# A change to a kernel

A Trainium2 kernel in Tile. Each change is traced through the code before it is run; then its result is given, and at the end why.

## The inputs

From the reference program:

~~~python
kernel_name = 'mk_sandwich_d1_jaxref_r8_55a8c5'
~~~

The reference program's inputs, by name, type and shape:

~~~text
L0_attn_x: float32 [4, 1024, 256]
L0_attn_W_qkv: float32 [8192, 256]
L0_attn_W_z: float32 [4096, 256]
L0_attn_W_b: float32 [32, 256]
L0_attn_W_a: float32 [32, 256]
L0_attn_W_out: float32 [256, 4096]
L0_attn_conv_w: float32 [8192, 4]
L0_attn_dt_bias: float32 [32]
L0_attn_A_log: float32 [32]
L0_attn_norm_w: float32 [128]
L0_ffn_lut: float32 [16]
L0_ffn_gate_idx: int32 [688, 256]
L0_ffn_up_idx: int32 [688, 256]
L0_ffn_down_idx: int32 [256, 688]
~~~

## The kernel

This version passes the check below. Parts that the changes do not touch are left out, as marked.

~~~python
from contextlib import ExitStack
from heapq import heapify, heappop, heappush
from itertools import chain
import concourse.bass as bass
import concourse.tile as tile
from concourse import mybir
from concourse._compat import with_exitstack
F32 = mybir.dt.float32
I32 = mybir.dt.int32
AF = mybir.ActivationFunctionType
ALU = mybir.AluOpType
P = 128
B, S, HID = 4, 1024, 256
NK, NV, D = 16, 32, 128
KCONV = 4
H = KCONV - 1
KEY, VAL = NK * D, NV * D
NT = B * S
NTILE = NT // P
KC = HID // P
HG = 4
NG = NV // HG
MG = HG // 2
C = 64
NPAIR = B // 2
NCH = S // C
BT = 2 * C
SB = 8
NSB = NTILE // SB
BS = 32
INTER, NLUT = 688, 16
LN_EPS, RMS_EPS, NRM2_MIN = 1e-5, 1e-6, 1e-24
LOG1P_SERIES = 1 / 64
BIG = 1e30
PIECE = 344
END = object()
OUT_LAG = 5
COMPUTE = {
# ... lines 39 to 43 left out
I_TILES = [(i, min(P, INTER - i)) for i in range(0, INTER, P)]
def bc(ap, shape):
    return ap.to_broadcast(shape)
@with_exitstack
# ... lines 48 to 64 left out
):
    nc = tc.nc
    V, A, G_, T_ = nc.vector, nc.scalar, nc.gpsimd, nc.tensor
    const = ctx.enter_context(tc.tile_pool(name="const", bufs=1))
    big = ctx.enter_context(tc.tile_pool(name="big", bufs=1))
    dram = ctx.enter_context(tc.tile_pool(name="dram", bufs=1, space=bass.MemoryType.DRAM))
    psum = ctx.enter_context(tc.tile_pool(name="psum", bufs=4, space=bass.MemoryType.PSUM))
    psum2 = ctx.enter_context(tc.tile_pool(name="psum2", bufs=2, space=bass.MemoryType.PSUM))
    def bank(name):
        return psum.tile([P, 512], F32, tag="ps", name=name)
    def two_banks(name):
        return psum2.tile([P, 2, 512], F32, tag="pp", name=name)
    def filled(name, val, cols=P):
        t = const.tile([P, cols], F32, name=name)
        G_.memset(t, val)
        return t
    def select(t, base, mult, pattern, op=ALU.is_ge):
        G_.affine_select(
            out=t, in_=t, compare_op=op, fill=0.0, base=base, pattern=pattern, channel_multiplier=mult
        )
    ones = filled("ones", 1.0, BS)
    ident = filled("ident", 1.0)
    select(ident, 0, 1, [[-1, P]], ALU.is_equal)
    triu = filled("triu", 1.0)
    select(triu, 0, -1, [[1, P]])
    G_.memset(triu[0:C, C:P], 0.0)
    slow = filled("slow", 1.0)
    select(slow, -1, 1, [[-1, P]])
    G_.memset(slow[C:P, 0:C], 0.0)
    triuc = const.tile([P, C], F32, name="triuc")
    for ab in range(2):
        half = slice(ab * C, (ab + 1) * C)
        G_.tensor_copy(triuc[half, :], triu[half, half])
    rsqrt = filled("rsqrt", -0.5, 1)
    above = const.tile([P, C], F32, name="above")
    G_.tensor_scalar(above, triuc, -1.0, BIG, ALU.add, ALU.mult)
    cw = const.tile([P, (2 * KEY + VAL) // P, KCONV], F32, name="cw")
    nc.sync.dma_start(cw, convw)
    nw = const.tile([P, 1], F32, name="nw")
    nc.sync.dma_start(nw, normw)
    lutb = const.tile([P, NLUT], F32, name="lutb")
    nc.sync.dma_start(lutb, lut.to_broadcast([P, NLUT]))
    xnT = big.tile([P, KC, B, H + S], F32, name="xnT")
    G_.memset(xnT[:, :, :, 0:H], 0.0)
    def by_rows(ps, rhs, ti):
        n, p = divmod(ti, NPAIR)
        for kc in range(KC):
            for ab in range(2):
                T_.matmul(
                    ps[ab * C : (ab + 1) * C, :],
                    lhsT=xnT[:, kc, 2 * p + ab, H + n * C : H + (n + 1) * C],
                    rhs=rhs(kc),
                    start=kc == 0,
                    stop=kc == KC - 1,
                )
    wgu_d = dram.tile([2, HID, INTER], F32, name="wgu_d")
    wd_d = dram.tile([INTER, HID], F32, name="wd_d")
    acc_d = dram.tile([NTILE, P, HID], F32, name="acc_d")
    DK = 6 * NTILE * HG
    dk_d = dram.tile([NG, P, DK], F32, name="dk_d")
    rows_d = dram.tile([NG, 2, NTILE * HG, C], F32, name="rows_d")
    def rows_of(t, n0, n, p, ab):
        r = (2 * p + ab) * S + n0 * C
        return t[r : r + n * C, :].rearrange("(n t) d -> t n d", t=C)
    def tile_rows(xt, p, ab):
        return xt.rearrange("q (n p) d -> q n p d", p=NPAIR)[ab * C : (ab + 1) * C, :, p, :]
    def layer_norm_stats(pool, src, n, tag):
        mv = pool.tile([P, n, 2], F32, tag=f"mv{tag}", name=f"mv{tag}")
        for i in range(n):
            st = pool.tile([P, 6], F32, tag=f"st{tag}", name=f"st{tag}")
            V.bn_stats(st, src(i))
            V.bn_aggr(mv[:, i, :], st)
        r = pool.tile([P, n], F32, tag=f"r{tag}", name=f"r{tag}")
        G_.tensor_scalar_add(r, mv[:, :, 1], LN_EPS)
        G_.tensor_tensor(r, r, bc(rsqrt, [P, n]), ALU.pow)
        return mv, r
    def normed_to(dst, src, mv, r, i):
        V.tensor_scalar(dst, src, mv[:, i, 0:1], r[:, i : i + 1], ALU.subtract, ALU.mult)
    def transposed(dst, srcs):
        for kc in range(KC):
            pt = bank("pt")
            for i, src in enumerate(srcs):
                T_.transpose(pt[:, i * P : (i + 1) * P], src[:, kc * P : (kc + 1) * P], ident)
            to = dst(kc)
            A.copy(to, pt if len(to.shape) == 2 else pt.rearrange("p (n b t) -> p n b t", n=2, b=B))
    with tc.tile_pool(name="pre", bufs=2) as pre, tc.tile_pool(name="gates", bufs=1) as gp:
        wb = gp.tile([P, KC, 2 * NV], F32, name="wb")
        nc.sync.dma_start(wb, wba.rearrange("(c p) n -> p c n", p=P))
        dtr = gp.tile([P, NV], F32, name="dtr")
        nc.sync.dma_start(dtr, dtb.to_broadcast([P, NV]))
        nea = gp.tile([P, NV], F32, name="nea")
        nc.sync.dma_start(nea, alog.to_broadcast([P, NV]))
        ba = gp.tile([P, NTILE, 2 * NV], F32, name="ba")
        sel = []
        for ab in range(2):
            rows = gp.tile([P, P], F32, name=f"sel{ab}")
            G_.memset(rows, 0.0)
            G_.memset(rows[ab * C : (ab + 1) * C, :], 1.0)
            sel.append(rows)
        for s in range(NSB):
            xt = pre.tile([P, SB, HID], F32, name="xt")
            for p in range(NPAIR):
                for ab in range(2):
                    nc.sync.dma_start(tile_rows(xt, p, ab), rows_of(x, 4 * s, 4, p, ab))
            mv, r = layer_norm_stats(pre, lambda i: xt[:, i, :], SB, "a")
            for i in range(SB):
                normed_to(xt[:, i, :], xt[:, i, :], mv, r, i)
            for h in range(2):
                at = H + (4 * s + 2 * h) * C
                transposed(
                    lambda kc: xnT[:, kc, :, at : at + BT].rearrange("p b (n t) -> p n b t", n=2),
                    [xt[:, 4 * h + i, :] for i in range(4)],
                )
            pg = bank("pg")
            for i in range(SB):
                by_rows(pg[:, i * 64 : (i + 1) * 64], lambda kc: wb[:, kc, :], s * SB + i)
            A.copy(ba[:, s * SB : (s + 1) * SB, :], pg.rearrange("p (t n) -> p t n", n=64))
        full = [P, NTILE, NV]
        gl = gp.tile(full, F32, name="gl")
        beta = gp.tile(full, F32, name="beta")
        A.activation(beta, ba[:, :, 0:NV], AF.Sigmoid)
        A.activation(nea, nea, AF.Exp)
        V.tensor_scalar_mul(nea, nea, -1.0)
        y = gp.tile(full, F32, name="y")
        u = gp.tile(full, F32, name="u")
        w = gp.tile(full, F32, name="w")
        d = gp.tile(full, F32, name="d")
        l = gp.tile(full, F32, name="l")
        V.tensor_tensor(y, ba[:, :, NV:], bc(dtr.unsqueeze(1), full), ALU.add)
        A.activation(u, y, AF.Abs)
        A.activation(u, u, AF.Exp, scale=-1.0)
        V.tensor_scalar_add(w, u, 1.0)
        A.activation(l, w, AF.Ln)
        V.tensor_scalar(d, w, -1.0, LOG1P_SERIES / 2, ALU.add, ALU.max)
        V.reciprocal(d, d)
        V.tensor_mul(l, l, d)
        V.tensor_mul(l, l, u)
        V.tensor_scalar(w, u, -1 / 4, 1 / 3, ALU.mult, ALU.add)
        V.tensor_mul(w, w, u)
        V.scalar_tensor_tensor(w, w, -1 / 2, u, ALU.add, ALU.mult)
        V.scalar_tensor_tensor(w, w, 1.0, u, ALU.add, ALU.mult)
        V.tensor_sub(l, l, w)
        V.scalar_tensor_tensor(l, u, LOG1P_SERIES, l, ALU.is_gt, ALU.mult)
        V.tensor_add(l, l, w)
        V.tensor_scalar_max(y, y, 0.0)
        V.tensor_add(y, y, l)
        V.tensor_tensor(gl, y, bc(nea.unsqueeze(1), full), ALU.mult)
        nth = NTILE * HG
        for g in range(NG):
            hs = slice(g * HG, (g + 1) * HG)
            dk = pre.tile([P, DK], F32, tag="dk", name="dk")
            ps = bank("pgate")
            for i, lhs in enumerate((triu, slow)):
                T_.matmul(ps[:, i * nth : (i + 1) * nth], lhsT=lhs, rhs=gl[:, :, hs], start=True, stop=True)
            A.activation(dk[:, 0 : 2 * nth], ps[:, 0 : 2 * nth], AF.Exp)
            V.tensor_copy(dk[:, 2 * nth : 3 * nth], ps[:, 0:nth])
            ps = bank("pgate")
            for ab in range(2):
                T_.matmul(
                    ps[:, ab * nth : (ab + 1) * nth], lhsT=sel[ab], rhs=gl[:, :, hs], start=True, stop=True
                )
            el = dk[:, 4 * nth : 6 * nth].rearrange("p (t a h) -> p a t h", a=2, h=HG)
            A.activation(el, ps[:, 0 : 2 * nth].rearrange("p (a t h) -> p a t h", a=2, h=HG), AF.Exp)
            V.tensor_copy(dk[:, 3 * nth : 4 * nth].rearrange("p (t h) -> p t h", h=HG), beta[:, :, hs])
            ps = bank("prow")
            T_.transpose(ps[:, :P], dk[:, 2 * nth : 3 * nth], ident)
            rows = pre.tile([P, P], F32, tag="rows", name="rows")
            A.copy(rows, ps[:, :P])
            for ab in range(2):
                nc.sync.dma_start(rows_d[g, ab], rows[:, ab * C : (ab + 1) * C])
            nc.sync.dma_start(dk_d[g], dk)
    def lut_pieces(pool):
        jobs = []
        for n, idx in ((0, gidx), (1, uidx)):
            for r in range(KC):
                for h in range(INTER // PIECE):
                    rows, cols = slice(r * P, (r + 1) * P), slice(h * PIECE, (h + 1) * PIECE)
                    jobs.append((idx[rows, cols], wgu_d[n, rows, cols], P, PIECE))
        for r, n in I_TILES:
            jobs.append((didx[r : r + n, :], wd_d[r : r + n, :], n, HID))
        for src, dst, n, cols in jobs:
            ix = pool.tile([P, PIECE], I32, tag="lx", name="lx")
            w = pool.tile([P, PIECE], F32, tag="lw", name="lw")
            nc.sync.dma_start(ix[:n, :cols], src)
            for e in range(NLUT):
                t = pool.tile([P, PIECE], F32, tag="lt", name="lt") if e else None
                o = t if e else w
                G_.tensor_scalar(
                    o[:n, :cols], ix[:n, :cols], float(e), lutb[:n, e : e + 1], ALU.is_equal, ALU.mult
                )
                if e:
                    G_.tensor_add(w[:n, :cols], w[:n, :cols], t[:n, :cols])
                yield
            nc.sync.dma_start(dst, w[:n, :cols])
    with ExitStack() as main:
        w1 = main.enter_context(tc.tile_pool(name="w1", bufs=1))
        w2 = main.enter_context(tc.tile_pool(name="w2", bufs=2))
        sc = main.enter_context(tc.tile_pool(name="sc", bufs=1))
        sd = main.enter_context(tc.tile_pool(name="sd", bufs=5, space=bass.MemoryType.DRAM))
        pieces = lut_pieces(sc)
        def t4(name, bufs=1):
            return sc.tile([P, HG, P], F32, tag=name, name=name, bufs=bufs)
        h4 = [P, HG, P]
        def as4(ps):
            return ps.rearrange("p (h i) -> p h i", h=HG)
        NZ = 3
        zeroed = {}
        for name in ("ue", "ae"):
            zeroed[name] = [w1.tile(h4, F32, tag=f"{name}{i}", name=name) for i in range(NZ)]
            for t in zeroed[name]:
                G_.memset(t, 0.0)
        NQ = SB * HG * 2 // 4
        pads = [w1.tile([P, NQ, P], F32, tag=f"pad{i}", name="pad") for i in range(2)]
        for t in pads:
            G_.memset(t, 0.0)
        states = [w1.tile([P, 2, HG, P], F32, tag=f"S{p}", name="S") for p in range(NPAIR)]
        wsrc = wqkv.rearrange("(c p) (n i) -> p c n i", p=P, i=P)
        w_qk, w_v, w_z, w_o, dks = {}, {}, {}, {}, {}
        def load_qk(g):
            wq = w1.tile([P, KC, 2 * MG, P], F32, tag="wq", name="wq")
            for j, at in enumerate((MG * g, NK + MG * g)):
                for kc in range(KC):
                    nc.sync.dma_start(wq[:, kc, MG * j : MG * (j + 1), :], wsrc[:, kc, at : at + MG, :])
            w_qk[g] = wq
            dk = w2.tile([P, DK], F32, tag="dkm", name="dkm")
            nc.sync.dma_start(dk, dk_d[g])
            nth = NTILE * HG
            views = [dk[:, i * nth : (i + 1) * nth].rearrange("p (t h) -> p t h", h=HG) for i in range(4)]
            views.append(dk[:, 4 * nth :].rearrange("p (t a h) -> p t a h", a=2, h=HG))
            dks[g] = views
        def load_v(g):
            wv = w1.tile([P, KC, HG, P], F32, tag="wv", name="wv")
            at = 2 * NK + HG * g
            for kc in range(KC):
                nc.sync.dma_start(wv[:, kc, :, :], wsrc[:, kc, at : at + HG, :])
            w_v[g] = wv
        def load_z(g):
            rows = slice(g * HG * P, (g + 1) * HG * P)
            wzs = w1.tile([P, KC, HG * P], F32, tag="wzs", name="wzs")
            nc.sync.dma_start(wzs, wz[:, rows].rearrange("(c p) n -> p c n", p=P))
            w_z[g] = wzs
        def load_o(g):
            rows = slice(g * HG * P, (g + 1) * HG * P)
            wo = w1.tile([P, HG, HID], F32, tag="wo", name="wo")
            nc.sync.dma_start(wo, wout[rows, :].rearrange("(h p) n -> p h n", p=P))
            G_.tensor_scalar_mul(wo, wo, nw)
            w_o[g] = wo
        class Super:
            def __init__(self, n):
                self.g, self.s = divmod(n, NSB)
                self.t0 = self.s * SB
                self.first = self.s == 0
                self.last = self.s == NSB - 1
                self.qk, self.qku, self.vt, self.cores, self.rr, self.exp = {}, {}, {}, {}, {}, {}
        supers = [Super(n) for n in range(NG * NSB)]
        def channel(k, blk, n, far):
            last = k.last and blk == 1
            if n < 2 * MG:
                m, j = divmod(n, 2)
                if n == 0:
                    k.qk[blk] = [
                        w1.tile([P, 2, NPAIR, 2, 2, C], F32, tag=f"qk{i}", name=f"qk{i}", bufs=2)
                        for i in range(MG)
                    ]
                    if blk == 0:
                        k.qkd = sd.tile([SB, P, MG, 2, 2 * C], F32, tag="qkd", name="qkd")
                    if k.g not in w_qk:
                        load_qk(k.g)
                wt = w_qk[k.g][:, :, MG * j + m, :]
                ch = (NK if j else 0) + MG * k.g + m
                dst = k.qk[blk][m][:, :, :, 1 - j, :, :]
            else:
                h = n - 2 * MG
                if h == 0:
                    k.vt[blk] = [
                        w1.tile([P, 512], F32, tag="vt", name="vt", bufs=2 * HG) for _ in range(HG)
                    ]
                    if k.g not in w_v:
                        load_v(k.g)
                wt = w_v[k.g][:, :, h, :]
                ch = 2 * NK + HG * k.g + h
                dst = k.vt[blk][h].rearrange("p (n q a t) -> p n q a t", n=2, q=NPAIR, a=2)
            ps = two_banks("pp").rearrange("p q (a t) -> p (q a) t", a=2)
            c0 = (k.t0 // NPAIR + 2 * blk) * C
            for p in range(NPAIR):
                for kc in range(KC):
                    T_.matmul(
                        ps[:, 2 * p : 2 * p + 2, : H + BT],
                        lhsT=wt[:, kc, :],
                        rhs=xnT[:, kc, 2 * p : 2 * p + 2, c0 : c0 + H + BT],
                        start=kc == 0,
                        stop=kc == KC - 1,
                    )
            if last and k.g + 1 < NG:
                if n == 2 * MG - 1:
                    load_qk(k.g + 1)
                if n == 2 * MG + HG - 1:
                    load_v(k.g + 1)
            cv = sc.tile([P, B, BT], F32, tag="cv", name="cv", bufs=3)
            A.activation(cv, ps[:, :, H : H + BT], AF.Copy, scale=cw[:, ch, H : H + 1])
            yield far
            for i in reversed(range(H)):
                V.scalar_tensor_tensor(cv, ps[:, :, i : i + BT], cw[:, ch, i : i + 1], cv, ALU.mult, ALU.add)
                if i == H - 1:
                    yield 1
            yield 2
            A.activation(dst, cv.rearrange("p (q a) (n t) -> p n q a t", a=2, n=2), AF.Silu)
            if n < 2 * MG:
                nc.sync.dma_start(
                    k.qkd[4 * blk : 4 * blk + 4, :, m, 1 - j, :].rearrange("u p t -> p u t"),
                    dst.rearrange("p n q a t -> p (n q) (a t)"),
                )
        def norms(k, blk):
            if blk == 0:
                k.n2 = w2.tile([P, SB, MG, 2], F32, tag="n2", name="n2", bufs=5)
                k.cc = w2.tile([P, SB, HG], F32, tag="cc", name="cc", bufs=5)
                k.ncd = w2.tile([P, SB, HG], F32, tag="ncd", name="ncd", bufs=5)
                k.ms = w2.tile([P, SB, HG], F32, tag="ms", name="ms", bufs=5)
                k.ltd = sd.tile([P, SB, HG, C], F32, tag="ltd", name="ltd")
                k.atd = sd.tile([P, SB, HG, C], F32, tag="atd", name="atd")
                k.vd, k.vtd = (sd.tile([P, BS, BS], F32, tag=f"vd{i}", name="vd") for i in range(2))
                k.nd = sd.tile([P, NQ, BS], F32, tag="nd", name="nd")
            us = slice(4 * blk, 4 * blk + 4)
            squares = []
            for m in range(MG):
                for j in range(2):
                    src = k.qk[blk][m][:, :, :, j, :, :].rearrange("p n q a t -> p (n q) (a t)")
                    sq = sc.tile([P, 4, P], F32, tag="sq", name="sq", bufs=4)
                    A.activation(sq, src, AF.Square)
                    squares.append(sq)
                yield
            ps = bank("pn")
            for q, sq in enumerate(squares):
                T_.matmul(
                    ps[q * BS : (q + 1) * BS, :],
                    lhsT=ones,
                    rhs=sq.rearrange("p i t -> p (i t)"),
                    start=True,
                    stop=True,
                )
            nT = sc.tile([P, 4, P], F32, tag="sq", name="nT", bufs=4)
# ... lines 406 to 416 left out
            rk = w2.tile([P, 4, MG], F32, tag="rk", name="rk")
# ... lines 418 to 428 left out
        def roots(k):
            k.nnk = w2.tile([P, SB, MG], F32, tag="nnk", name="nnk", bufs=5)
            A.activation(k.nnk, k.n2[:, :, :, 0], AF.Sqrt)
            A.mul(k.nnk, k.nnk, -1.0)
            yield
        def scores(k, blk):
# ... lines 435 to 437 left out
            for u0 in us:
                th = (k.t0 + u0) * HG
                dc = sc.tile(sh, F32, tag="dc", name="dc", bufs=2)
# ... lines 441 to 457 left out
            for n, (u0, dc) in enumerate(zip(us, dcs)):
# ... lines 459 to 473 left out
                for name, j, dst in (("lT", 0, k.ltd), ("aT", 1, k.atd)):
                    o = sc.tile(sh, F32, tag=name, name=name)
# ... lines 476 to 482 left out
        def invert(k):
            lb = sc.tile([P, BS, BS], F32, tag="lb", name="lb")
# ... lines 485 to 488 left out
            v = sc.tile([P, BS, BS], F32, tag="v", name="v")
            G_.memset(v, 0.0)
            G_.memset(v.rearrange("p c i -> p (c i)")[:, :: BS + 1], 1.0)
            yield
            for j in range(BS - 1):
                w = BS - 1 - j
                sh = [P, j + 1, w]
                t = sc.tile([P, BS * BS // 4], F32, tag="rank1", name="rank1", bufs=2)
                t = t[:, : (j + 1) * w].rearrange("p (c i) -> p c i", i=w)
                V.tensor_tensor(t, bc(v[:, 0 : j + 1, j : j + 1], sh), bc(lb[:, j : j + 1, j + 1 :], sh), ALU.mult)
                V.tensor_tensor(v[:, 0 : j + 1, j + 1 :], v[:, 0 : j + 1, j + 1 :], t, ALU.subtract)
                if j < BS - 2:
                    yield
            nc.sync.dma_start(k.vd, v)
            k.lb, k.v = lb, v
        def build(k):
            pad1, pad2 = pads
            mt = sc.tile([P, NQ, BS], F32, tag="mt", name="mt")
# ... lines 507 to 532 left out
            m1 = sc.tile([P, NQ, BS], F32, tag="m1", name="m1")
# ... lines 534 to 546 left out
            nb = sc.tile([P, NQ, BS], F32, tag="mt", name="nb")
            A.activation(nb, ps.rearrange("p (w i) -> p w i", i=BS), AF.Copy, scale=-1.0)
            nc.sync.dma_start(k.nd, nb)
        def expand(k, u):
            at = (supers.index(k) * SB + u) % NZ
            ue, ae = (zeroed[name][at] for name in ("ue", "ae"))
            for q in range(4):
                rows = slice(q * BS, (q + 1) * BS)
                src = k.vd[q * BS + u * HG : q * BS + (u + 1) * HG, :, :]
                nc.sync.dma_start(ue[rows, :, rows], src.rearrange("h c i -> c h i"))
            for ab in range(2):
                a0 = ab * C
                lo, hi = slice(a0, a0 + BS), slice(a0 + BS, a0 + C)
                hb, w = divmod(u * HG, NQ)
                q = slice((2 * ab + hb) * BS, (2 * ab + hb + 1) * BS)
                nc.sync.dma_start(ue[lo, :, hi], k.nd[q, w : w + HG, :])
                half = slice(a0, a0 + C)
                nc.sync.dma_start(ae[half, :, half], k.atd[half, u, :, :])
            k.exp[u] = ue, ae
            qku = sc.tile([P, MG, 2, 2, C], F32, tag="qku", name="qku", bufs=2)
            nc.sync.dma_start(qku.rearrange("p m j a t -> p m j (a t)"), k.qkd[u])
            k.qku[u] = qku
        def step(k, u):
# ... lines 570 to 575 left out
            S_ = states[p]
# ... lines 577 to 606 left out
            ue, ae = k.exp.pop(u)
            def applied(w, src, name):
                ps = bank(name)
                for h in range(HG):
                    T_.matmul(as4(ps)[:, h, :], lhsT=w[:, h, :], rhs=src[:, h, :], start=True, stop=True)
                return ps
# ... lines 613 to 615 left out
            if not last:
# ... lines 617 to 621 left out
                kt = sc.tile([P, MG, P], F32, tag="kt", name="kt")
# ... lines 623 to 636 left out
            junk = sc.tile([P, P], F32, tag="junk", name="junk")
# ... lines 638 to 654 left out
        def rms(k, blk):
            us = slice(4 * blk, 4 * blk + 4)
            rr = w2.tile([P, 4, HG], F32, tag="rr", name="rr", bufs=3)
            eq = w2.tile([P, 4, MG], F32, tag="eq", name="eq")
# ... lines 659 to 672 left out
        def project_out(k, u):
# ... lines 674 to 676 left out
            ac = sc.tile([P, HID], F32, tag="ac", name="ac", bufs=3)
# ... lines 678 to 706 left out
            if end:
                load_o(k.g + 1)
        def drain(*gens):
            for gen in gens:
                for _ in gen:
                    pass
        place, due, count = 0, [], 0
        def resume(gen):
            nonlocal count
            wait = next(gen, None)
            if wait:
                heappush(due, (place + wait, count, gen))
                count += 1
        def go(gen):
            nonlocal place
            late = [entry for entry in due if entry[2] is gen]
            while late:
                due.remove(late[0])
                heapify(due)
                resume(gen)
                late = [entry for entry in due if entry[2] is gen]
            if gen is not None:
                resume(gen)
            place += 1
            while due and due[0][0] <= place:
                resume(heappop(due)[2])
        load_qk(0)
        load_v(0)
        load_z(0)
        load_o(0)
        older, gated, started = None, None, {}
        def work(kind, n, *args):
            if not 0 <= n < len(supers):
                return None
            key = (kind, n, *args)
            if key not in started:
                started[key] = kind(supers[n], *args)
            return started[key]
        LQ = 2 * SB + 5
        LV = SB // 2
        SLOTS = [
# ... lines 748 to 756 left out
        NU = NTILE // 4
        row2 = [P, 2, HID]
        def raw(tag, bufs, shape=h4):
            return w1_or_sc[tag].tile(shape, F32, tag=tag, name=tag, bufs=bufs)
# ... lines 761 to 777 left out
        def weights_ffn():
            ffn["wgu"] = [
                t.rearrange("p w i -> p (w i)")[:, : KC * INTER].rearrange("p (c i) -> p c i", c=KC) for t in pads
            ]
            for n in range(2):
                nc.sync.dma_start(ffn["wgu"][n], wgu_d[n].rearrange("(c p) i -> p c i", p=P))
        def last_ffn():
            flat = lambda t: t.rearrange("p " + " ".join("abcde"[: len(t.shape) - 1]) + " -> p (" + " ".join("abcde"[: len(t.shape) - 1]) + ")")
            hs = [raw("vt", 2 * HG, [P, 512]) for _ in range(2 * HG)] + [flat(raw("cv", 3, [P, B, BT])) for _ in range(3)]
            ffn["h"] = hs + [flat(raw("x0", 1))]
            ffn["y"] = [flat(raw("core", OUT_LAG)).rearrange("p (i d) -> p i d", d=HID) for _ in range(4)]
        def rows2(name, v, ring):
            pair = [ffn[name][(2 * v + i) % (2 * ring)] for i in range(2)]
            return pair, [pair[i // 2][:, i % 2, :] for i in range(4)]
        def chunk_rows(t, n, ab):
            return t.rearrange("(p b t) d -> b t p d", p=NPAIR, b=2)[ab, n * C : (n + 1) * C]
        def fetch(v):
            xt, _ = rows2("x", v, 4)
            acb, _ = rows2("a", v, 2)
            for i in range(2):
                for ab in range(2):
                    nc.sync.dma_start(xt[i][ab * C : (ab + 1) * C], chunk_rows(x, 2 * v + i, ab))
                at = 4 * v + 2 * i
                nc.sync.dma_start(acb[i], acc_d[at : at + 2].rearrange("t p d -> p t d"))
        def prepared(v):
# ... lines 803 to 808 left out
            for i in range(4):
                normed_to(acb[i], acb[i], mv, r, i)
                G_.tensor_add(xt[i], xt[i], acb[i])
            yield
            mv, r = layer_norm_stats(w2, lambda i: xt[i], 4, "c")
            yield
            for i in range(4):
                normed_to(acb[i], xt[i], mv, r, i)
            yield
            at = H + v * BT
            for kc in range(KC):
                pt = bank("pt")
# ... lines 821 to 841 left out
        def down(v, i):
            _, y = rows2("y", v, 2)
            py = bank("py")
            for n, (_, k) in enumerate(I_TILES):
                T_.matmul(
                    py[:, :HID],
                    lhsT=ffn["h"][v % 2 * len(I_TILES) + n][:k, i * P : (i + 1) * P],
                    rhs=ffn["wd"][n // 4][:k, n % 4, :],
                    start=n == 0,
                    stop=n == len(I_TILES) - 1,
                )
            A.copy(y[i], py[:, :HID])
        def ended(v, tiles):
            _, y = rows2("y", v, 2)
            xp, xt = rows2("x", v, 4)
            mv, r = layer_norm_stats(w2, lambda i: y[tiles[i]], len(tiles), f"d{len(tiles)}")
            yield
            for n, i in enumerate(tiles):
                normed_to(y[i], y[i], mv, r, n)
                G_.tensor_add(xt[i], xt[i], y[i])
                if i % 2:
                    for ab in range(2):
                        nc.sync.dma_start(chunk_rows(out, 2 * v + i // 2, ab), xp[i // 2][ab * C : (ab + 1) * C])
            yield
        def early_ffn():
            begin_ffn()
            gens = [prepared(v) for v in range(2)]
            for gen in gens:
                next(gen)
            yield
            for gen in gens:
                while next(gen, END) is not END:
                    yield
            gens = [prepared(v) for v in range(2, 4)]
            weights_ffn()
            for gen in gens:
                next(gen)
            yield
            for two in range(5):
                for gen in gens:
                    next(gen, None)
                yield
        EARLY = len(supers) * SB - 16
        early = early_ffn()
        units = [(k, u) for k in supers for u in range(SB)]
        with tc.manual_schedule(engines=COMPUTE):
            for s in range(-LQ, len(units)):
                n, i = divmod(s, SB)
                nq, iq = divmod(s + LQ, SB)
                nv, iv = divmod(s + LV, SB)
                gens = {}
                newer = step(*units[s]) if s >= 0 else None
                for c in "01234":
                    gens["N" + c], gens["O" + c] = newer, older
                gens["J"] = older
                gens["T"] = gens["U"] = gated
                gated = project_out(*units[s - OUT_LAG]) if s >= OUT_LAG else None
                gens["Z"] = gated
                if 0 <= nv < len(supers):
                    gens["A"] = channel(supers[nv], iv // 4, 2 * MG + iv % 4, 2)
                if nq < len(supers):
                    gens["B"] = channel(supers[nq], iq // 4, iq % 4, 1)
                inv = work(invert, nq - 1 if iq >= 4 else nq - 2)
                made = work(build, nq - 2)
                root = [work(rms, *divmod(s // 4 - 1, 2))] + ([work(roots, n + 1)] if i == 4 else [])
                ahead = units[s + 1] if 0 <= s + 1 < len(units) else None
                if ahead and ahead[1]:
                    expand(*ahead)
                for name in SLOTS[iq].split():
# ... lines 911 to 922 left out
                    elif c == "s":
                        gen = work(scores, *divmod(block, 2))
                    elif c == "b":
                        gen = made
                    else:
                        gen = gens.get(name)
                    go(gen)
                    if name == "O4":
                        next(pieces, None)
                        if ahead and not ahead[1]:
                            expand(*ahead)
                if inv and iq == 2:
                    drain(inv)
                older = newer
                if s >= EARLY:
                    next(early, None)
            drain(older)
            drain(rms(supers[-1], 1))
            drain(*(gen for _, _, gen in sorted(due)))
            drain(early)
            last_ffn()
            rest = [gated] + [project_out(*unit) for unit in units[len(units) - OUT_LAG :]]
# ... lines 945 to 983 left out
):
# ... lines 985 to 1005 left out
    for name, v in ins.items():
        v = np.ascontiguousarray(v)
        arrays[f"in_{name}"] = v
        args.append(
            nc.dram_tensor(f"in_{name}", v.shape, mybir.dt.from_np(v.dtype), kind="ExternalInput").ap()
        )
    args.append(nc.dram_tensor("out_y", (NT, HID), F32, kind="ExternalOutput").ap())
# ... lines 1013 to 1017 left out
~~~

## The check

Each version is built for the chip and then run in the instruction-level simulator with its race detector on. The run must end, and the outputs must be finite and agree with the reference within bounds. A version can fail by a data race, a semaphore race, a deadlock, NaN or inf, wrong values, a read of memory that it has not written, or a refusal by the build. The simulator fills memory that was never written with NaN and refuses most reads of bytes that still belong to an earlier tile. Tile gives a tile its slot at its first write; tiles of one tag take their slots in the order in which the code first writes them, while other ready work may be reordered; a deadlock over slots is found when the kernel is built.

## Change 1, to the kernel above

~~~diff
--- before.py
+++ after.py
@@ -82,7 +82,7 @@
         G_.affine_select(
             out=t, in_=t, compare_op=op, fill=0.0, base=base, pattern=pattern, channel_multiplier=mult
         )
-    ones = filled("ones", 1.0, BS)
+    ones = filled("ones", 1.0)
     ident = filled("ident", 1.0)
     select(ident, 0, 1, [[-1, P]], ALU.is_equal)
     triu = filled("triu", 1.0)
@@ -99,11 +99,8 @@
     above = const.tile([P, C], F32, name="above")
     G_.tensor_scalar(above, triuc, -1.0, BIG, ALU.add, ALU.mult)
     cw = const.tile([P, (2 * KEY + VAL) // P, KCONV], F32, name="cw")
-    nc.sync.dma_start(cw, convw)
     nw = const.tile([P, 1], F32, name="nw")
-    nc.sync.dma_start(nw, normw)
     lutb = const.tile([P, NLUT], F32, name="lutb")
-    nc.sync.dma_start(lutb, lut.to_broadcast([P, NLUT]))
     xnT = big.tile([P, KC, B, H + S], F32, name="xnT")
     G_.memset(xnT[:, :, :, 0:H], 0.0)
     def by_rows(ps, rhs, ti):
@@ -121,13 +118,7 @@
     wd_d = dram.tile([INTER, HID], F32, name="wd_d")
     acc_d = dram.tile([NTILE, P, HID], F32, name="acc_d")
     DK = 6 * NTILE * HG
-    dk_d = dram.tile([NG, P, DK], F32, name="dk_d")
     rows_d = dram.tile([NG, 2, NTILE * HG, C], F32, name="rows_d")
-    def rows_of(t, n0, n, p, ab):
-        r = (2 * p + ab) * S + n0 * C
-        return t[r : r + n * C, :].rearrange("(n t) d -> t n d", t=C)
-    def tile_rows(xt, p, ab):
-        return xt.rearrange("q (n p) d -> q n p d", p=NPAIR)[ab * C : (ab + 1) * C, :, p, :]
     def layer_norm_stats(pool, src, n, tag):
         mv = pool.tile([P, n, 2], F32, tag=f"mv{tag}", name=f"mv{tag}")
         for i in range(n):
@@ -140,99 +131,6 @@
         return mv, r
     def normed_to(dst, src, mv, r, i):
         V.tensor_scalar(dst, src, mv[:, i, 0:1], r[:, i : i + 1], ALU.subtract, ALU.mult)
-    def transposed(dst, srcs):
-        for kc in range(KC):
-            pt = bank("pt")
-            for i, src in enumerate(srcs):
-                T_.transpose(pt[:, i * P : (i + 1) * P], src[:, kc * P : (kc + 1) * P], ident)
-            to = dst(kc)
-            A.copy(to, pt if len(to.shape) == 2 else pt.rearrange("p (n b t) -> p n b t", n=2, b=B))
-    with tc.tile_pool(name="pre", bufs=2) as pre, tc.tile_pool(name="gates", bufs=1) as gp:
-        wb = gp.tile([P, KC, 2 * NV], F32, name="wb")
-        nc.sync.dma_start(wb, wba.rearrange("(c p) n -> p c n", p=P))
-        dtr = gp.tile([P, NV], F32, name="dtr")
-        nc.sync.dma_start(dtr, dtb.to_broadcast([P, NV]))
-        nea = gp.tile([P, NV], F32, name="nea")
-        nc.sync.dma_start(nea, alog.to_broadcast([P, NV]))
-        ba = gp.tile([P, NTILE, 2 * NV], F32, name="ba")
-        sel = []
-        for ab in range(2):
-            rows = gp.tile([P, P], F32, name=f"sel{ab}")
-            G_.memset(rows, 0.0)
-            G_.memset(rows[ab * C : (ab + 1) * C, :], 1.0)
-            sel.append(rows)
-        for s in range(NSB):
-            xt = pre.tile([P, SB, HID], F32, name="xt")
-            for p in range(NPAIR):
-                for ab in range(2):
-                    nc.sync.dma_start(tile_rows(xt, p, ab), rows_of(x, 4 * s, 4, p, ab))
-            mv, r = layer_norm_stats(pre, lambda i: xt[:, i, :], SB, "a")
-            for i in range(SB):
-                normed_to(xt[:, i, :], xt[:, i, :], mv, r, i)
-            for h in range(2):
-                at = H + (4 * s + 2 * h) * C
-                transposed(
-                    lambda kc: xnT[:, kc, :, at : at + BT].rearrange("p b (n t) -> p n b t", n=2),
-                    [xt[:, 4 * h + i, :] for i in range(4)],
-                )
-            pg = bank("pg")
-            for i in range(SB):
-                by_rows(pg[:, i * 64 : (i + 1) * 64], lambda kc: wb[:, kc, :], s * SB + i)
-            A.copy(ba[:, s * SB : (s + 1) * SB, :], pg.rearrange("p (t n) -> p t n", n=64))
-        full = [P, NTILE, NV]
-        gl = gp.tile(full, F32, name="gl")
-        beta = gp.tile(full, F32, name="beta")
-        A.activation(beta, ba[:, :, 0:NV], AF.Sigmoid)
-        A.activation(nea, nea, AF.Exp)
-        V.tensor_scalar_mul(nea, nea, -1.0)
-        y = gp.tile(full, F32, name="y")
-        u = gp.tile(full, F32, name="u")
-        w = gp.tile(full, F32, name="w")
-        d = gp.tile(full, F32, name="d")
-        l = gp.tile(full, F32, name="l")
-        V.tensor_tensor(y, ba[:, :, NV:], bc(dtr.unsqueeze(1), full), ALU.add)
-        A.activation(u, y, AF.Abs)
-        A.activation(u, u, AF.Exp, scale=-1.0)
-        V.tensor_scalar_add(w, u, 1.0)
-        A.activation(l, w, AF.Ln)
-        V.tensor_scalar(d, w, -1.0, LOG1P_SERIES / 2, ALU.add, ALU.max)
-        V.reciprocal(d, d)
-        V.tensor_mul(l, l, d)
-        V.tensor_mul(l, l, u)
-        V.tensor_scalar(w, u, -1 / 4, 1 / 3, ALU.mult, ALU.add)
-        V.tensor_mul(w, w, u)
-        V.scalar_tensor_tensor(w, w, -1 / 2, u, ALU.add, ALU.mult)
-        V.scalar_tensor_tensor(w, w, 1.0, u, ALU.add, ALU.mult)
-        V.tensor_sub(l, l, w)
-        V.scalar_tensor_tensor(l, u, LOG1P_SERIES, l, ALU.is_gt, ALU.mult)
-        V.tensor_add(l, l, w)
-        V.tensor_scalar_max(y, y, 0.0)
-        V.tensor_add(y, y, l)
-        V.tensor_tensor(gl, y, bc(nea.unsqueeze(1), full), ALU.mult)
-        nth = NTILE * HG
-        for g in range(NG):
-            hs = slice(g * HG, (g + 1) * HG)
-            dk = pre.tile([P, DK], F32, tag="dk", name="dk")
-            ps = bank("pgate")
-            for i, lhs in enumerate((triu, slow)):
-                T_.matmul(ps[:, i * nth : (i + 1) * nth], lhsT=lhs, rhs=gl[:, :, hs], start=True, stop=True)
-            A.activation(dk[:, 0 : 2 * nth], ps[:, 0 : 2 * nth], AF.Exp)
-            V.tensor_copy(dk[:, 2 * nth : 3 * nth], ps[:, 0:nth])
-            ps = bank("pgate")
-            for ab in range(2):
-                T_.matmul(
-                    ps[:, ab * nth : (ab + 1) * nth], lhsT=sel[ab], rhs=gl[:, :, hs], start=True, stop=True
-                )
-            el = dk[:, 4 * nth : 6 * nth].rearrange("p (t a h) -> p a t h", a=2, h=HG)
-            A.activation(el, ps[:, 0 : 2 * nth].rearrange("p (a t h) -> p a t h", a=2, h=HG), AF.Exp)
-            V.tensor_copy(dk[:, 3 * nth : 4 * nth].rearrange("p (t h) -> p t h", h=HG), beta[:, :, hs])
-            ps = bank("prow")
-            T_.transpose(ps[:, :P], dk[:, 2 * nth : 3 * nth], ident)
-            rows = pre.tile([P, P], F32, tag="rows", name="rows")
-            A.copy(rows, ps[:, :P])
-            for ab in range(2):
-                nc.sync.dma_start(rows_d[g, ab], rows[:, ab * C : (ab + 1) * C])
-            nc.sync.dma_start(dk_d[g], dk)
     def lut_pieces(pool):
         jobs = []
         for n, idx in ((0, gidx), (1, uidx)):
@@ -271,12 +169,8 @@
         zeroed = {}
         for name in ("ue", "ae"):
             zeroed[name] = [w1.tile(h4, F32, tag=f"{name}{i}", name=name) for i in range(NZ)]
-            for t in zeroed[name]:
-                G_.memset(t, 0.0)
         NQ = SB * HG * 2 // 4
         pads = [w1.tile([P, NQ, P], F32, tag=f"pad{i}", name="pad") for i in range(2)]
-        for t in pads:
-            G_.memset(t, 0.0)
         states = [w1.tile([P, 2, HG, P], F32, tag=f"S{p}", name="S") for p in range(NPAIR)]
         wsrc = wqkv.rearrange("(c p) (n i) -> p c n i", p=P, i=P)
         w_qk, w_v, w_z, w_o, dks = {}, {}, {}, {}, {}
@@ -286,12 +180,6 @@
                 for kc in range(KC):
                     nc.sync.dma_start(wq[:, kc, MG * j : MG * (j + 1), :], wsrc[:, kc, at : at + MG, :])
             w_qk[g] = wq
-            dk = w2.tile([P, DK], F32, tag="dkm", name="dkm")
-            nc.sync.dma_start(dk, dk_d[g])
-            nth = NTILE * HG
-            views = [dk[:, i * nth : (i + 1) * nth].rearrange("p (t h) -> p t h", h=HG) for i in range(4)]
-            views.append(dk[:, 4 * nth :].rearrange("p (t a h) -> p t a h", a=2, h=HG))
-            dks[g] = views
         def load_v(g):
             wv = w1.tile([P, KC, HG, P], F32, tag="wv", name="wv")
             at = 2 * NK + HG * g
@@ -309,6 +197,110 @@
             nc.sync.dma_start(wo, wout[rows, :].rearrange("(h p) n -> p h n", p=P))
             G_.tensor_scalar_mul(wo, wo, nw)
             w_o[g] = wo
+        wb = sc.tile([P, MG, P], F32, tag="kt", name="wb")[:, :KC, : 2 * NV]
+        dtr = w1.tile([P, NV], F32, name="dtr")
+        nea = w1.tile([P, NV], F32, name="nea")
+        ba = w1.tile([P, NTILE, 2 * NV], F32, name="ba")
+        def chunk_rows(t, n, ab):
+            return t.rearrange("(p b t) d -> b t p d", p=NPAIR, b=2)[ab, n * C : (n + 1) * C]
+        def first_norm(v):
+            xt = []
+            for n in range(2):
+                t = t4("core", OUT_LAG).rearrange("p h i -> p (h i)").rearrange("p (i d) -> p i d", d=HID)
+                for ab in range(2):
+                    nc.sync.dma_start(t[ab * C : (ab + 1) * C], chunk_rows(x, 2 * v + n, ab))
+                xt += [t[:, i, :] for i in range(2)]
+            yield
+            mv, r = layer_norm_stats(w2, lambda i: xt[i], 4, "b")
+            for i in range(4):
+                normed_to(xt[i], xt[i], mv, r, i)
+            yield
+            at = H + v * BT
+            for kc in range(KC):
+                pt = bank("pt")
+                for i in range(4):
+                    T_.transpose(pt[:, i * P : (i + 1) * P], xt[i][:, kc * P : (kc + 1) * P], ident)
+                A.copy(
+                    xnT[:, kc, :, at : at + BT].rearrange("p b (n t) -> p n b t", n=2),
+                    pt.rearrange("p (n b t) -> p n b t", n=2, b=B),
+                )
+            pg = bank("pg")
+            for i in range(4):
+                by_rows(pg[:, i * 2 * NV : (i + 1) * 2 * NV], lambda kc: wb[:, kc, :], 4 * v + i)
+            A.copy(ba[:, 4 * v : 4 * v + 4, :], pg[:, : 8 * NV].rearrange("p (t n) -> p t n", t=4))
+            yield
+        def gates(g, t0, t1):
+            nth = NTILE * HG
+            if t0 == 0:
+                dk = w2.tile([P, DK], F32, tag="dkm", name="dkm")
+                views = [dk[:, i * nth : (i + 1) * nth].rearrange("p (t h) -> p t h", h=HG) for i in range(4)]
+                views.append(dk[:, 4 * nth :].rearrange("p (t a h) -> p t a h", a=2, h=HG))
+                dks[g] = views
+                dk_of[g] = dk
+            dk = dk_of[g]
+            n = (t1 - t0) * HG
+            hs = slice(g * HG, (g + 1) * HG)
+            sh = [P, t1 - t0, HG]
+            def th(t):
+                return t.rearrange("p (t h) -> p t h", h=HG)
+            y, u, w, beta = (dk[:, i * nth + t0 * HG : i * nth + t1 * HG] for i in range(4))
+            last = dk[:, 4 * nth + 2 * t0 * HG : 4 * nth + 2 * t1 * HG]
+            d, l = last[:, :n], last[:, n:]
+            V.tensor_tensor(th(y), ba[:, t0:t1, NV + g * HG : NV + (g + 1) * HG], bc(dtr[:, hs].unsqueeze(1), sh), ALU.add)
+            yield
+            A.activation(u, y, AF.Abs)
+            A.activation(u, u, AF.Exp, scale=-1.0)
+            A.activation(th(beta), ba[:, t0:t1, hs], AF.Exp, scale=-1.0)
+            if g == 0 and t0 == 0:
+                A.activation(nea, nea, AF.Exp)
+            yield
+            V.tensor_scalar_add(w, u, 1.0)
+            V.tensor_scalar_add(beta, beta, 1.0)
+            V.reciprocal(beta, beta)
+            if g == 0 and t0 == 0:
+                V.tensor_scalar_mul(nea, nea, -1.0)
+            yield
+            A.activation(l, w, AF.Ln)
+            yield
+            V.tensor_scalar(d, w, -1.0, LOG1P_SERIES / 2, ALU.add, ALU.max)
+            V.reciprocal(d, d)
+            V.tensor_mul(l, l, d)
+            V.tensor_mul(l, l, u)
+            V.tensor_scalar(w, u, -1 / 4, 1 / 3, ALU.mult, ALU.add)
+            V.tensor_mul(w, w, u)
+            yield
+            V.scalar_tensor_tensor(w, w, -1 / 2, u, ALU.add, ALU.mult)
+            V.scalar_tensor_tensor(w, w, 1.0, u, ALU.add, ALU.mult)
+            V.tensor_sub(l, l, w)
+            V.scalar_tensor_tensor(l, u, LOG1P_SERIES, l, ALU.is_gt, ALU.mult)
+            V.tensor_add(l, l, w)
+            V.scalar_tensor_tensor(l, y, 0.0, l, ALU.max, ALU.add)
+            V.tensor_tensor(th(l), th(l), bc(nea[:, hs].unsqueeze(1), sh), ALU.mult)
+            yield
+            ps = bank("pgate")
+            for i, lhs in enumerate((triu, slow)):
+                T_.matmul(ps[:, i * n : (i + 1) * n], lhsT=lhs, rhs=l, start=True, stop=True)
+            ps2 = bank("pgate")
+            for ab in range(2):
+                half = slice(ab * C, (ab + 1) * C)
+                T_.matmul(ps2[:, ab * n : (ab + 1) * n], lhsT=ones[half, :], rhs=l[half], start=True, stop=True)
+            two = dk[:, 0 : 2 * nth].rearrange("p (s x) -> p s x", s=2)[:, :, t0 * HG : t1 * HG]
+            A.activation(two, ps[:, : 2 * n].rearrange("p (s x) -> p s x", s=2), AF.Exp)
+            A.activation(
+                last.rearrange("p (t a h) -> p a t h", a=2, h=HG),
+                ps2[:, : 2 * n].rearrange("p (a t h) -> p a t h", a=2, h=HG),
+                AF.Exp,
+            )
+            V.tensor_copy(w, ps[:, 0:n])
+            yield
+            ps = bank("prow")
+            T_.transpose(ps[:n, :P], w, ident)
+            rows = sc.tile([P, P], F32, tag="rows", name="rows")
+            A.copy(rows[:n], ps[:n, :P])
+            for ab in range(2):
+                nc.sync.dma_start(rows_d[g, ab, t0 * HG : t1 * HG], rows[:n, ab * C : (ab + 1) * C])
+            yield
+        dk_of = {}
         class Super:
             def __init__(self, n):
                 self.g, self.s = divmod(n, NSB)
@@ -362,11 +354,17 @@
                     load_v(k.g + 1)
             cv = sc.tile([P, B, BT], F32, tag="cv", name="cv", bufs=3)
             A.activation(cv, ps[:, :, H : H + BT], AF.Copy, scale=cw[:, ch, H : H + 1])
-            yield far
-            for i in reversed(range(H)):
-                V.scalar_tensor_tensor(cv, ps[:, :, i : i + BT], cw[:, ch, i : i + 1], cv, ALU.mult, ALU.add)
-                if i == H - 1:
-                    yield 1
+            if far:
+                yield far
+                for i in reversed(range(H)):
+                    V.scalar_tensor_tensor(cv, ps[:, :, i : i + BT], cw[:, ch, i : i + 1], cv, ALU.mult, ALU.add)
+                    if i == H - 1:
+                        yield 1
+            else:
+                for i in reversed(range(H)):
+                    t = w1.tile([P, 512], F32, tag="vt", name="tap", bufs=2 * HG).rearrange("p (b t) -> p b t", b=B)
+                    A.activation(t, ps[:, :, i : i + BT], AF.Copy, scale=cw[:, ch, i : i + 1])
+                    G_.tensor_add(cv, cv, t)
             yield 2
             A.activation(dst, cv.rearrange("p (q a) (n t) -> p n q a t", a=2, n=2), AF.Silu)
             if n < 2 * MG:
@@ -397,7 +395,7 @@
             for q, sq in enumerate(squares):
                 T_.matmul(
                     ps[q * BS : (q + 1) * BS, :],
-                    lhsT=ones,
+                    lhsT=ones[:, :BS],
                     rhs=sq.rearrange("p i t -> p (i t)"),
                     start=True,
                     stop=True,
@@ -493,7 +491,7 @@
             for j in range(BS - 1):
                 w = BS - 1 - j
                 sh = [P, j + 1, w]
-                t = sc.tile([P, BS * BS // 4], F32, tag="rank1", name="rank1", bufs=2)
+                t = sc.tile([P, BS * BS // 4], F32, tag="rank1", name="rank1")
                 t = t[:, : (j + 1) * w].rearrange("p (c i) -> p c i", i=w)
                 V.tensor_tensor(t, bc(v[:, 0 : j + 1, j : j + 1], sh), bc(lb[:, j : j + 1, j + 1 :], sh), ALU.mult)
                 V.tensor_tensor(v[:, 0 : j + 1, j + 1 :], v[:, 0 : j + 1, j + 1 :], t, ALU.subtract)
@@ -730,10 +728,33 @@
             place += 1
             while due and due[0][0] <= place:
                 resume(heappop(due)[2])
-        load_qk(0)
-        load_v(0)
-        load_z(0)
-        load_o(0)
+        SLOTS_G = NSB * SB
+        coming = {}
+        def ahead_gates(s):
+            g = s // SLOTS_G + 1
+            if g < NG:
+                if g not in coming:
+                    coming[g] = gates(g, 0, NTILE)
+                next(coming[g])
+        norms_1 = [first_norm(v) for v in range(NTILE // 4)]
+        gates_0 = [gates(0, 0, SB), gates(0, SB, NTILE)]
+        def started_up(s):
+            v = s + LQ + 1
+            if v < len(norms_1):
+                drain(norms_1[v])
+                if v + 2 < len(norms_1):
+                    next(norms_1[v + 2])
+            for n, at in enumerate((0, len(norms_1))):
+                if s + LQ == at:
+                    for _ in range(4):
+                        next(gates_0[n])
+                if s + LQ == at + 1:
+                    drain(gates_0[n])
+            if v + 1 < len(norms_1):
+                next(norms_1[v + 1])
+            if v == 2:
+                for t in (*zeroed["ue"], *zeroed["ae"], *pads):
+                    G_.memset(t, 0.0)
         older, gated, started = None, None, {}
         def work(kind, n, *args):
             if not 0 <= n < len(supers):
@@ -789,8 +810,6 @@
         def rows2(name, v, ring):
             pair = [ffn[name][(2 * v + i) % (2 * ring)] for i in range(2)]
             return pair, [pair[i // 2][:, i % 2, :] for i in range(4)]
-        def chunk_rows(t, n, ab):
-            return t.rearrange("(p b t) d -> b t p d", p=NPAIR, b=2)[ab, n * C : (n + 1) * C]
         def fetch(v):
             xt, _ = rows2("x", v, 4)
             acb, _ = rows2("a", v, 2)
@@ -810,7 +829,7 @@
                 normed_to(acb[i], acb[i], mv, r, i)
                 G_.tensor_add(xt[i], xt[i], acb[i])
             yield
-            mv, r = layer_norm_stats(w2, lambda i: xt[i], 4, "c")
+            mv, r = layer_norm_stats(w2, lambda i: xt[i], 4, "b")
             yield
             for i in range(4):
                 normed_to(acb[i], xt[i], mv, r, i)
@@ -854,7 +873,7 @@
         def ended(v, tiles):
             _, y = rows2("y", v, 2)
             xp, xt = rows2("x", v, 4)
-            mv, r = layer_norm_stats(w2, lambda i: y[tiles[i]], len(tiles), f"d{len(tiles)}")
+            mv, r = layer_norm_stats(w2, lambda i: y[tiles[i]], len(tiles), "b" if len(tiles) == 4 else "d")
             yield
             for n, i in enumerate(tiles):
                 normed_to(y[i], y[i], mv, r, n)
@@ -885,6 +904,21 @@
         early = early_ffn()
         units = [(k, u) for k in supers for u in range(SB)]
         with tc.manual_schedule(engines=COMPUTE):
+            next(norms_1[0])
+            nc.sync.dma_start(wb, wba.rearrange("(c p) n -> p c n", p=P))
+            load_qk(0)
+            next(norms_1[1])
+            nc.sync.dma_start(dtr, dtb.to_broadcast([P, NV]))
+            nc.sync.dma_start(nea, alog.to_broadcast([P, NV]))
+            nc.sync.dma_start(cw, convw)
+            nc.sync.dma_start(nw, normw)
+            nc.sync.dma_start(lutb, lut.to_broadcast([P, NLUT]))
+            load_v(0)
+            load_z(0)
+            load_o(0)
+            drain(norms_1[0])
+            next(norms_1[2])
+            next(norms_1[1])
             for s in range(-LQ, len(units)):
                 n, i = divmod(s, SB)
                 nq, iq = divmod(s + LQ, SB)
@@ -900,7 +934,7 @@
                 if 0 <= nv < len(supers):
                     gens["A"] = channel(supers[nv], iv // 4, 2 * MG + iv % 4, 2)
                 if nq < len(supers):
-                    gens["B"] = channel(supers[nq], iq // 4, iq % 4, 1)
+                    gens["B"] = channel(supers[nq], iq // 4, iq % 4, 0 if s < -LV and iq % 2 else 1)
                 inv = work(invert, nq - 1 if iq >= 4 else nq - 2)
                 made = work(build, nq - 2)
                 root = [work(rms, *divmod(s // 4 - 1, 2))] + ([work(roots, n + 1)] if i == 4 else [])
@@ -927,13 +961,20 @@
                     else:
                         gen = gens.get(name)
                     go(gen)
+                    if name == "s" and s >= 0 and s % SLOTS_G in (4, 8, 12):
+                        ahead_gates(s)
                     if name == "O4":
-                        next(pieces, None)
+                        if s >= 0:
+                            next(pieces, None)
                         if ahead and not ahead[1]:
                             expand(*ahead)
                 if inv and iq == 2:
                     drain(inv)
                 older = newer
+                if s < 0:
+                    started_up(s)
+                elif s % SLOTS_G in (3, 5, 9, 10, 13):
+                    ahead_gates(s)
                 if s >= EARLY:
                     next(early, None)
             drain(older)
~~~

### Trace

1. The hunks, in order.
- `ones` widens to [128,128].
- The loads of `cw`, `nw`, `lutb` move into the manual schedule.
- `dk_d`, `rows_of`, `tile_rows`, `transposed` and the pools `pre` and `gates` go.
- The memsets of `zeroed` and `pads` move to `started_up`.
- `load_qk` no longer fills `dks`.
- New: `wb` (tag `kt`), `dtr`, `nea`, `ba` in `w1`, `first_norm` (tags `core`, `b`, banks `pt`, `pg`), `gates` (tags `dkm`, `rows`, banks `pgate`, `prow`).
- `channel` gains a `far == 0` path on tag `vt`.
- `norms` uses `ones[:, :BS]`; `rank1` drops to one slot.
- `ahead_gates`, `started_up`; `chunk_rows` moves up; statistics tags become `b` and `d`.
- A prologue; `far` for B; `pieces` only for s >= 0; the gate calls.

2. Constants: NTILE=32, NSB=4, NG=8, nth=128, DK=768, LQ=21, LV=4, SLOTS_G=32, eight `norms_1`.

3. `first_norm` pacing, three yields each. Prologue: 0 loaded, 1 loaded, 0 drained, 2 loaded, 1 normed. At s=-21, v=1: drain 1, load 3, norm 2. At s=-20: drain 2, load 4, norm 3. At s=-15: drain 7. No `next` passes a third yield. `core` has 5 slots: when 3 loads, 1 is traced to its end, so tiles of 2 and 3 (four) are live. The slot cycle closes.

4. Does B read `xnT` before it is written? `c0 = (t0//2 + 2*blk)*64`, width 131. Block j = 2·super+blk reads columns 128j..128j+130; `first_norm(j)` writes from `H + v*BT` = 3+128j to 130+128j, and j-1 or the memset covers the first three. Block j starts at s+21=4j; `norms_1[j]` drains at the end of s+21=j-1, with block 0 in the prologue. Always earlier.

5. Row layout: `chunk_rows` gives batch 2p+ab, chunk 2v+n; `xt[i]` with i=2n+p is tile 4v+i, as `divmod(ti, NPAIR)` wants. The transposed columns run (n, p, ab, t), which matches `n=2, b=B`. `pg` uses 4×64=256 columns.

6. `gates_0[0]` reads `ba[:, 0:8]` at s=-21 after `drain(norms_1[1])`, which writes tiles 4..7. `gates_0[1]` reads 8..31 at s+21=8, after the last drain at 6. `nea` is exponentiated and negated in the first four steps of (0,0) only. `dks[0]` exists from the end of s=-21; its readers in `norms` and `scores` are left out.

7. Scratch in `dk`: for (0,8), `last` = columns 512..575, d=512..543, l=544..575. For (8,32): 576..767, n=96. These match the `(t a h)` view at 4·nth+8t. `l` holds gl in (t h) order. It is read by all four matmuls before the activation overwrites `last`, and Tile orders that write after the reads. `two` fills sections 0 and 1, `w` section 2, `beta` section 3 as 1/(1+exp(-x)). An exp overflow needs x below about -88, out of reach for a normalised projection. `max(y,0)+l` equals the old pair of lines.

8. `ahead_gates` count: `gates` has eight yields (after y, the activations, the reciprocal, Ln, two vector groups, the copy, the DMAs). Calls per group: five at 3, 5, 9, 10, 13, plus one per slot named "s" at 4, 8, 12. `SLOTS` is left out; s%32=4, 12 give iq=1 and 8 gives iq=5. Eight calls result if each has one "s". Group g+1 finishes at 13; its B channel starts at s+21=32(g+1), residue 11, and scores follow a block later. `dkm` has two slots; group g+1 writes at residue 3 into the slot of g-1, whose last step is drained at about residue 0. This is close, and later readers are left out.

9. The `far == 0` path: `tap` is [128,4,128], read from PSUM by ScalarE only; GpSimd adds SBUF tiles. It runs while s < -4; channel A first takes `vt` at nv=0, s=-4. Each tap is released after its add. `wb` holds the single `kt` slot until `first_norm(7)`, long before `step` at s=0. `rank1` with one slot alternates write and read on VectorE, ordered by Tile.

10. The memsets of `ue`, `ae`, `pads` come at v=2, s=-20. `build` needs nq-2 >= 0, s >= -5, and `expand` starts at s=-1. Both later. `pieces` needs 14 jobs ×16 = 224 steps plus one; s=0..239 offers 240 before `EARLY`=240 if each row has one O4. It fits.

11. The new `ps2` matmuls:
`T_.matmul(ps2[:, ab * n : (ab + 1) * n], lhsT=ones[half, :], rhs=l[half], start=True, stop=True)`.
The removed form used `sel[ab]` with all 128 contraction rows, one full-array tile. Now ab=0 contracts partitions 0..63 and ab=1 partitions 64..127. By the Trainium skill's "TensorE: Matmul & The Clock Gate", the row tile position follows the operands' start partition, and matmuls in distinct row groups run concurrently. So these are row tiles 0 and 64. Both have M=128, so both write all four quadrants of the one tile `ps2`, which is one bank of 512 fp32: columns 0..31 and 32..63 in the first call.

12. Does anything separate them? They are neighbours on TensorE. Neither reads what the other writes, and both inputs, `ones` and `l`, are ready already, so no wait falls between them. Tile gives two TensorE instructions on one bank queue order only, which does not suffice across row tiles. The Trainium skill's "PSUM — Partial Sum Buffer" states that two TensorE writes from different row tiles of one tiling mode into one bank × quadrant raise the collision, at four or more fp32 columns each; n is 32, 96 or 128. Completion in program order does not stop the overlap. By contrast `by_rows` uses K=128 with different column tiles, so it writes different quadrants. The second `start=True` only clears bits, and nothing accumulates, so the flags are harmless. The collision stands, first met in `drain(gates_0[0])` at s=-20.

13. Space. Added per partition: `ba` 32×64×4 = 8192 B, `ones` +384, `dtr` and `nea` 256, `rows` 512. Removed: `rank1` 1024 and some small statistics tags. Net growth is about 8 KiB, now live through the main phase. The total cannot be formed, since tiles are allocated in left-out lines. The trimming of tags suggests a tight budget, so a refusal for space stays possible but unproven.

14. Weighing. The data flow, indices and slot cycles close on the printed lines, and several pacing points rest on left-out code. The one fault that the printed lines establish is the pair of row-tile matmuls into `ps2`, present on every schedule from the first gate call. A build refusal for space would come earlier but is only possible. The forecast is a PSUM bank conflict.

Verdict before the run: it fails with a data race (chance of passing: 22 in 100).

### Result

The version failed with a data race.

~~~text
PsumBankConflict: PSUM bank conflict (core 0): PE WRITE(pgate_384) and the earlier PE WRITE(pgate_384) both use PSUM bank 2, partitions 0-31, and nothing orders them: the earlier instruction is PE instruction #83 and engine PE is only synchronized with PE instructions through #64. PSUM collision: two Tensor Engine matmuls from different row tiles (stationary operands at SBUF partitions 0 and 64, tiling mode 64x128) write the same PSUM bank quadrant (partitions 0-127 and 0-127) without ordering. The PE array runs different row tiles of one tiling mode concurrently; on trn2 this is NRT error 1004 (PSUM_COLLISION) at 4 or more fp32 columns per matmul and silently wrong sums at 1-2 columns.
Prior Instruction I-385 :  PE Matmult out=[dt.float32@pgate_384_set:[[512, 128], [1, 32]]] in=[dt.float32@dkm_283_set+544:[[768, 64], [1, 32]], dt.float32@ones_69_set:[[128, 64], [1, 128]]] start_tensor_calc=True stop_tensor_calc=True tile_size=(64, 128) tile_position=(0, 0) 
Current Instruction I-386 :  PE Matmult out=[dt.float32@pgate_384_set+32:[[512, 128], [1, 32]]] in=[dt.float32@dkm_283_set+49696:[[768, 64], [1, 32]], dt.float32@ones_69_set+8192:[[128, 64], [1, 128]]] start_tensor_calc=True stop_tensor_calc=True tile_size=(64, 128) tile_position=(64, 0)  update:S[PE_49]+=2
~~~

## Trying a fix

Steps 11 and 12 found it: I-385 and I-386 are the `ab` = 0 and 1 matmuls, `tile_position` (0, 0) and (64, 0), on the columns at 0 and +32 of `pgate_384`, bank 2. Each row tile needs its own bank; finishing `ps` first keeps only two `pgate` tiles open.

~~~diff
--- before.py
+++ after.py
@@ -281,16 +281,14 @@
             for i, lhs in enumerate((triu, slow)):
                 T_.matmul(ps[:, i * n : (i + 1) * n], lhsT=lhs, rhs=l, start=True, stop=True)
-            ps2 = bank("pgate")
+            two = dk[:, 0 : 2 * nth].rearrange("p (s x) -> p s x", s=2)[:, :, t0 * HG : t1 * HG]
+            A.activation(two, ps[:, : 2 * n].rearrange("p (s x) -> p s x", s=2), AF.Exp)
+            V.tensor_copy(w, ps[:, 0:n])
+            sums = [bank("pgate") for _ in range(2)]
             for ab in range(2):
                 half = slice(ab * C, (ab + 1) * C)
-                T_.matmul(ps2[:, ab * n : (ab + 1) * n], lhsT=ones[half, :], rhs=l[half], start=True, stop=True)
-            two = dk[:, 0 : 2 * nth].rearrange("p (s x) -> p s x", s=2)[:, :, t0 * HG : t1 * HG]
-            A.activation(two, ps[:, : 2 * n].rearrange("p (s x) -> p s x", s=2), AF.Exp)
-            A.activation(
-                last.rearrange("p (t a h) -> p a t h", a=2, h=HG),
-                ps2[:, : 2 * n].rearrange("p (a t h) -> p a t h", a=2, h=HG),
-                AF.Exp,
-            )
-            V.tensor_copy(w, ps[:, 0:n])
+                T_.matmul(sums[ab][:, :n], lhsT=ones[half, :], rhs=l[half], start=True, stop=True)
+            ends = last.rearrange("p (t a h) -> p a t h", a=2, h=HG)
+            for ab in range(2):
+                A.activation(ends[:, ab, :, :], th(sums[ab][:, :n]), AF.Exp)
             yield
             ps = bank("prow")
~~~

The two half sums now write different live PSUM tiles, so their row tiles never share a bank. Both matmuls still read `l` before either activation overwrites `last`. The segment takes three `ps` slots instead of two, but only two are open together, as before, and SBUF use is unchanged. What remains is a fault that the first one hid, such as the count of `ahead_gates` calls, which rests on left-out `SLOTS`, or the two `dkm` slots. Passing is likelier than not. Chance of passing: 77 in 100.

The patched version passed the check.

The run confirms that separate banks end the conflict and that no second fault stood behind it in the simulator; the patched version was not run on a chip. The patch cures the fault and adds no order between the two matmuls. It gives up the single `ps2` bank and the single activation over both halves. Evacuating `ps` before the sums was not tested alone, so its need is not proven. Nor does it keep only two `pgate` tiles open: that holds in the order of the code alone. The sums read `ones` and `l` and nothing that the readers of `ps` write, so with four `ps` slots they may be written while `ps` is still being read, and three may be in use at once.

## Why change 1 failed

The deciding rule is in the Trainium skill's "PSUM — Partial Sum Buffer", and the message agrees: two TensorE writes from different row tiles of one tiling mode into one bank × quadrant, with nothing ordering them, collide at four or more fp32 columns. A run on the chip would be harmed too, ending with error 1004. The kernel before the change was safe because `lhsT=sel[ab]` spanned all 128 rows, a single row tile.

The trace in hindsight. Steps 11 and 12 decided it, and they hold. Steps 6, 8, 10 and 13 rested partly on left-out lines: the readers of `dks` and `dkm`, the rows of `SLOTS`, and the tile allocations. The doubt over space in step 13 is settled, since the version was built and ran. The patched version keeps the gate pacing, the two `dkm` slots and the `pieces` count unchanged, so those doubts close for the simulator's check. The trace named no second fault, and none showed.

To carry over. When a change replaces a masked 128-row stationary operand with partition slices such as `ones[half, :]`, the matmuls become different row tiles. Check that their outputs do not share a PSUM bank × quadrant unless a wait or an explicit drain separates them.
